# Halving the node blocks of the first layer: block starts, seen-epochs, hand-off buffers and the step timetable around them

A Trainium2 kernel in Tile, reviewed for correctness before it was run.

## The reference

~~~python
import numpy as np
import jax
import jax.numpy as jnp
def _softmax(x, axis=-1):
    return jax.nn.softmax(x, axis=axis)
def _gelu(x):
    return jax.nn.gelu(x, approximate=True)
def _silu(x):
    return jax.nn.silu(x)
def _sigmoid(x):
    return jax.nn.sigmoid(x)
def _layernorm(x, axis=-1, eps=1e-05):
    m = jnp.mean(x, axis=axis, keepdims=True)
    v = jnp.var(x, axis=axis, keepdims=True)
    return (x - m) / jnp.sqrt(v + eps)
def _scatter_add(tgt, idx, src, axis=0):
    return tgt.at[idx].add(src)
def _segment_sum(src, seg, n):
    return jax.ops.segment_sum(src, seg, n)
kernel_name = 'mk_gnn_resnorm_d1_gnn_r8_82d4e1'
def setup_inputs(seed: int=0):
    np.random.seed(seed)
    _w = jnp.asarray
    def _rec_inputs():
        import jax
        import jax.numpy as jnp
        _gk = jax.random.key(seed)
        x = -0.000202 + 1 * jax.random.normal(jax.random.fold_in(_gk, 1), (12500, 128), jnp.float32)
        src = jax.random.randint(jax.random.fold_in(_gk, 2), (200000,), 0, 12500, jnp.int32)
        dst = jax.random.randint(jax.random.fold_in(_gk, 3), (200000,), 0, 12500, jnp.int32)
        _o = jnp.argsort(dst, stable=True)
        src = src[_o]
        dst = dst[_o]
        edge_attr_42 = 0.000171677 + 1.0001 * jax.random.normal(jax.random.fold_in(_gk, 11), (200000, 42), jnp.float32)
        edge_weight = jax.random.uniform(jax.random.fold_in(_gk, 13), (200000,), jnp.float32, 0.0, 0.999998)
        node_vec = jax.random.uniform(jax.random.fold_in(_gk, 14), (12500,), jnp.float32, 0.0, 0.999994)
        return (x, src, dst, edge_attr_42, edge_weight, node_vec)
    x, src, dst, edge_attr_42, edge_weight, node_vec = _rec_inputs()
    def _L0_gnn_setup():
        import jax, jax.numpy as jnp
        import numpy as np
        NODE_EMB_DIM = 16
        NUM_REL = 10
        def _rgcn_layer(x, src, dst, edge_type, w_rel, root, bias):
            N = x.shape[0]
            seg = dst * NUM_REL + edge_type
            xs = x[src]
            sums = jax.ops.segment_sum(xs, seg, num_segments=N * NUM_REL)
            cnt = jax.ops.segment_sum(jnp.ones(seg.shape, x.dtype), seg, num_segments=N * NUM_REL)
            mean = (sums / jnp.maximum(cnt, 1.0)[:, None]).reshape(N, NUM_REL, -1)
            return jnp.einsum('nrd,rdo->no', mean, w_rel) + x @ root + bias
        key = jax.random.key(seed)
        ks = jax.random.split(key, 10)
        N, E, C = (6250, 100000, 128)
        s = 1.0 / np.sqrt(C).astype(np.float32)
        x = jax.random.normal(ks[0], (N, C), jnp.float32)
        last_update = jax.random.uniform(ks[1], (N,), jnp.float32)
        t = jax.random.uniform(ks[2], (E,), jnp.float32)
        msg = jax.random.normal(ks[3], (E, 2 * NODE_EMB_DIM + NUM_REL), jnp.float32)
        w_rel1 = jax.random.normal(ks[4], (NUM_REL, C, C), jnp.float32) * s
        root1 = jax.random.normal(ks[5], (C, C), jnp.float32) * s
        b1 = jnp.zeros((C,), jnp.float32)
        w_rel2 = jax.random.normal(ks[6], (NUM_REL, C, C), jnp.float32) * s
        root2 = jax.random.normal(ks[7], (C, C), jnp.float32) * s
        b2 = jnp.zeros((C,), jnp.float32)
        edge_index = jax.random.randint(ks[8], (2, E), 0, N, dtype=jnp.int32)
        return dict(x=x, last_update=last_update, t=t, msg=msg, w_rel1=w_rel1, root1=root1, b1=b1, w_rel2=w_rel2, root2=root2, b2=b2, edge_index=edge_index)
    _L0_gnn_all = _L0_gnn_setup()
    _L0_gnn_in = {k: v for k, v in _L0_gnn_all.items() if k in ('w_rel1', 'root1', 'b1', 'w_rel2', 'root2', 'b2')}
    del _L0_gnn_all
    return {'x': x, 'src': src, 'dst': dst, 'edge_attr_42': edge_attr_42, 'edge_weight': edge_weight, 'node_vec': node_vec, 'L0_gnn_w_rel1': _L0_gnn_in['w_rel1'], 'L0_gnn_root1': _L0_gnn_in['root1'], 'L0_gnn_b1': _L0_gnn_in['b1'], 'L0_gnn_w_rel2': _L0_gnn_in['w_rel2'], 'L0_gnn_root2': _L0_gnn_in['root2'], 'L0_gnn_b2': _L0_gnn_in['b2']}
def reference(x, src, dst, edge_attr_42, edge_weight, node_vec, L0_gnn_w_rel1, L0_gnn_root1, L0_gnn_b1, L0_gnn_w_rel2, L0_gnn_root2, L0_gnn_b2):
    import jax
    import jax.numpy as jnp
    def _L0_gnn_ref(x, last_update, t, msg, w_rel1, root1, b1, w_rel2, root2, b2, edge_index):
        import jax, jax.numpy as jnp
        import numpy as np
        NODE_EMB_DIM = 16
        NUM_REL = 10
        def _rgcn_layer(x, src, dst, edge_type, w_rel, root, bias):
            N = x.shape[0]
            seg = dst * NUM_REL + edge_type
            xs = x[src]
            sums = jax.ops.segment_sum(xs, seg, num_segments=N * NUM_REL)
            cnt = jax.ops.segment_sum(jnp.ones(seg.shape, x.dtype), seg, num_segments=N * NUM_REL)
            mean = (sums / jnp.maximum(cnt, 1.0)[:, None]).reshape(N, NUM_REL, -1)
            return jnp.einsum('nrd,rdo->no', mean, w_rel) + x @ root + bias
        src, dst = (edge_index[0], edge_index[1])
        edge_type = jnp.argmax(msg[:, NODE_EMB_DIM:-NODE_EMB_DIM], axis=1).astype(jnp.int32)
        h = jax.nn.relu(_rgcn_layer(x, src, dst, edge_type, w_rel1, root1, b1))
        return _rgcn_layer(h, src, dst, edge_type, w_rel2, root2, b2)
    edge_index = jnp.stack([src, dst])
    x = _layernorm(x + _L0_gnn_ref(x, node_vec, edge_weight, edge_attr_42, L0_gnn_w_rel1, L0_gnn_root1, L0_gnn_b1, L0_gnn_w_rel2, L0_gnn_root2, L0_gnn_b2, edge_index), axis=-1)
    return x
_drawn_inputs = setup_inputs
def setup_inputs(seed=0):
    import zlib
    import numpy as np
    out = dict(_drawn_inputs(seed))
    spreads = {'L0_gnn_b1': (0.0, 0.1), 'L0_gnn_b2': (0.0, 0.386)}
    factors = {}
    for name, (base, spread) in spreads.items():
        noise = np.random.default_rng([zlib.crc32(name.encode()), seed]).standard_normal(out[name].shape)
        drawn = base * np.exp(spread * noise) if base else spread * noise
        out[name] = jnp.asarray(drawn.astype(out[name].dtype))
    for name, factor in factors.items():
        out[name] = (out[name] * factor).astype(out[name].dtype)
    return out
~~~

## The kernel before

This version passed the check below.

Parts that the change does not touch are left out, as marked.

~~~python
from contextlib import ExitStack
import concourse.bass as bass
import concourse.tile as tile
from concourse import bass_isa, mybir
from concourse.bass import ds
from concourse.masks import make_identity
from concourse._compat import with_exitstack
F32 = mybir.dt.float32
BF16 = mybir.dt.bfloat16
I32 = mybir.dt.int32
AF = mybir.ActivationFunctionType
ALU = mybir.AluOpType
AX = mybir.AxisListType
PSUM = bass.MemoryType.PSUM
DRAM = bass.MemoryType.DRAM
DVE = mybir.EngineType.DVE
SP = mybir.EngineType.SP
P = 128
NREL = 10
EMB = 16
RS = 32
WN = 12
KW = NREL * WN
WZ = 48
WMAX = 120
SPREAD = 128
G = 16
QB = 4
GB = 7
OB = 6
GQ = 8
GB2 = 8
AHEAD = 2
BEHIND = 2
LAND = 2
DB = 8
Q = 32
L = 40
CT = 128
YB = 512
RN = 2 * YB
RW = RN + WMAX
RT = 11
REACH = 560
SIGMAS = 4.25
KSEEN = (1, 21)
SPLIT = 63
LEAD = 40
LAST = 40
READY = 6
LOW = 1 << 13
TOPN = (1 << 14) - 1
OFF = 80
W = 128
GT = 125
EPS = 1e-5
FAR = 1 << 20
@with_exitstack
def rgcn_resnorm_kernel(ctx: ExitStack, tc: tile.TileContext, x, src, dst, attr, w_rel1, root1, b1,
                        w_rel2, root2, b2, out):
    nc = tc.nc
    N, C = x.shape
    E = src.shape[0]
    D = attr.shape[1]
    CE = CT * P
    NT = -(-E // P)
    NCH = -(-NT // CT)
    parts = [(t, min(QB, NT - t)) for t in range(0, NT, QB)]
    NPT = len(parts)
    CP = CT // QB
    NPAD = N + W
    starts = list(range(0, N - YB - 2 * P, YB))
    starts += list(range(starts[-1] + YB, N, P))
    lap = N // RN * RN
    assert lap in starts
    NBLK = len(starts)
    ranges = [[(a, b - a) for a, b in zip(starts, starts[1:] + [N])]]
    def done_after(k):
        if k == NBLK - 1:
            return NT
        f = starts[k + 1] / N
# ... lines 82 to 85 left out
    HALF = NT * P - E
    STEP = P * N // E
    assert STEP * E == P * N and C == P and E % GT == 0 and 0 < HALF < P and NT % CT and parts[-1][1] > 1
    assert all(s % P == 0 for s in starts)
    assert all(done_after(k) * STEP + OFF < starts[k] + RN for k in range(NBLK) if done_after(k) < NT)
    assert all(N <= starts[k] + RN for k in range(NBLK) if done_after(k) == NT)
    def finished_in(k):
        return -(-done_after(k) // QB) - 1 + BEHIND
    K0, K1 = KSEEN
    NR = (NT - QB * (finished_in(K0) + READY)) // RT
    T0 = NT - RT * NR
    ER = RT * P
    assert NR <= P and T0 <= 2 * CT and ER < 2048 and 2048 * LOW <= 1 << 24
    epochs = []
    for k in range(K0, K1 + 1):
        r = max(0, -(-(QB * (finished_in(k) + READY) - T0) // RT))
        assert r < NR and (not epochs or epochs[-1][1] < r)
        epochs.append((k, r))
    rows_of = [(k, r, (epochs + [(0, NR)])[i + 1][1]) for i, (k, r) in enumerate(epochs)]
    first_seen = {k: T0 + RT * r for k, r in epochs}
    def table_of(t):
        e = max(i for i, (_, r) in enumerate(epochs) if T0 + RT * r <= t)
# ... lines 108 to 133 left out
    for l, (a, last) in enumerate(((0, SPLIT), (SPLIT, NR))):
# ... lines 135 to 147 left out
        if not l:
            UX = slots // P
    NT2 = slots // P
    def floor_of(t):
        return starts[sum(done_after(k) <= t for k in range(NBLK - 1))]
    def bounds(t):
        return max(0, t * STEP - OFF, floor_of(t)), min(N - 1, t * STEP + OFF)
    def bounds2(u):
        return nodes_at(u, extent[u >= UX])
    def width2(u):
        w = row_width(rows_at(u, extent[u >= UX])[1])
        assert w <= WMAX
        return w
    const = ctx.enter_context(tc.tile_pool(name="const", bufs=1))
    dram = ctx.enter_context(tc.tile_pool(name="dram", bufs=1, space=DRAM))
    fin = ctx.enter_context(tc.tile_pool(name="fin", bufs=1))
    small = ctx.enter_context(tc.tile_pool(name="small", bufs=2))
    ps_f = ctx.enter_context(tc.tile_pool(name="ps_f", bufs=2, space=PSUM))
    hD = dram.tile([N, C], F32, name="hD")
    hT = dram.tile([C, N], F32, name="hT")
    XH = [dram.tile([N, 2 * C], F32, name=f"XH{i}") for i in range(2)]
    T2 = dram.tile([C, N], F32, name="T2")
    KD = dram.tile([1, L + NT * P + L], F32, name="KD")
    CN = dram.tile([1, NT * P], F32, name="CN")
    counts = dram.tile([RS, NPAD], F32, name="counts")
    fast = ctx.enter_context(ExitStack())
    keep = fast.enter_context(tc.tile_pool(name="keep", bufs=1))
    rows_ = fast.enter_context(tc.tile_pool(name="rows", bufs=2))
    gpool = fast.enter_context(tc.tile_pool(name="gpool", bufs=GB))
    dpool = fast.enter_context(tc.tile_pool(name="dpool", bufs=OB))
    first_layer = ExitStack()
    ps_z = first_layer.enter_context(tc.tile_pool(name="ps_z", bufs=5, space=PSUM))
    ps_c = first_layer.enter_context(tc.tile_pool(name="ps_c", bufs=1, space=PSUM))
    prep = first_layer.enter_context(tc.tile_pool(name="prep", bufs=1))
    eqp = first_layer.enter_context(tc.tile_pool(name="eqp", bufs=2))
    ident = const.tile([P, P], F32, name="ident")
    make_identity(nc, ident)
    idxE = keep.tile([P, NT], I32, name="idxE")
    keyE = keep.tile([P, NT], F32, name="keyE")
    wE = keep.tile([P, NT], F32, name="wE")
    cc = keep.tile([P, 2, NREL, RW], F32, name="cc")
# ... lines 189 to 200 left out
    def early(c, ins):
        if c < 1:
            tc.keep_in_program_order(ins)
            if first_index:
                tc.add_manual_dep(ins.ins, first_index.ins.name, behind, reason="the first gather waits for it")
        return ins
    def later(ins):
        for f in ahead:
            tc.add_manual_dep(ins.ins, f.ins.name, behind, reason="the first counts wait for it")
    def turned(t, c, shift=0):
# ... lines 211 to 213 left out
        pt = ps_f.tile([P, YB], F32, name="pf")
        nc.tensor.transpose(pt[:, :p], t[:p], ident[:p, :p])
        return pt, t0, p
    def to_edges(to, at, c):
        pt, t0, p = at
        return early(c, nc.vector.tensor_copy(to[:, t0:t0 + p], pt[:, :p]))
    def sources_in(c):
        p = chunk_rows(c)
        s_i = prep.tile([P, P], I32, name="s_i")
        rows_from(s_i, src, c, 0, P)
        return s_i
    def sources_turned(c, s_i):
        p = chunk_rows(c)
        s_f = prep.tile([P, P], F32, name="s_f")
        early(c, nc.vector.tensor_copy(s_f[:p], s_i[:p]))
        return turned(s_f, c)
    def sources(c):
# ... lines 231 to 233 left out
    columns = const.tile([P, W], F32, name="columns")
# ... lines 235 to 237 left out
    pads = const.tile([P, L + 1], I32, name="pads")
    nc.gpsimd.iota(pads, pattern=[[1, L + 1]], base=FAR, channel_multiplier=0)
    lane = const.tile([P, P], F32, name="lane")
    nc.gpsimd.iota(lane, pattern=[[1, P]], base=0, channel_multiplier=P,
                   allow_small_or_imprecise_dtypes=True)
    even = keep.tile([NCH, CT], F32, name="even")
    nc.gpsimd.iota(even, pattern=[[STEP, CT]], base=0, channel_multiplier=STEP * CT,
                   allow_small_or_imprecise_dtypes=True)
    place = const.tile([P, 1], F32, name="place")
    nc.gpsimd.iota(place, pattern=[[0, 1]], base=0, channel_multiplier=1, allow_small_or_imprecise_dtypes=True)
    low = const.tile([P, 1], F32, name="low")
    nc.gpsimd.iota(low, pattern=[[0, 1]], base=16 * (STEP * T0 - OFF), channel_multiplier=16 * STEP * RT,
                   allow_small_or_imprecise_dtypes=True)
    riota = const.tile([P, NREL], F32, name="riota")
    nc.vector.tensor_scalar(riota, iota[:, :NREL], -1.0, float(NREL), op0=ALU.mult, op1=ALU.add)
    bank = ps_c.tile([P, YB], F32, name="bank")
    at = [0]
    def in_bank(n):
        at[0] += n
        assert at[0] <= YB
        return bank[:, at[0] - n:at[0]]
    iotaP, riotaP, topP, kpP = in_bank(KW), in_bank(NREL), [in_bank(Q), in_bank(Q)], in_bank(P + 2 * L)
    nc.vector.tensor_copy(iotaP, columns[:, :KW])
    nc.vector.tensor_copy(riotaP, riota)
    identb = const.tile([P, P], BF16, name="identb")
    nc.vector.tensor_copy(identb, ident)
    eps = const.tile([P, 1], F32, name="eps")
    nc.vector.memset(eps, EPS)
    own = const.tile([P, P], F32, name="own")
# ... lines 267 to 270 left out
    fl = const.tile([P, 1], F32, name="fl")
    nc.vector.memset(fl, 0.0)
    negs = const.tile([1, HALF], F32, name="negs")
# ... lines 274 to 276 left out
    flag_i = const.tile([1, 1], I32, name="flag_i")
    b_i = keep.tile([NCH, CT], I32, name="b_i")
# ... lines 279 to 283 left out
    def places():
        off = keep.tile([NCH, CT], F32, name="off")
        early(0, nc.vector.tensor_tensor(off, b_i, even, op=ALU.subtract))
        b_f = keep.tile([NCH, CT], F32, name="b_f")
        lows = keep.tile([NCH, CT], F32, name="lows")
        early(0, nc.vector.memset(lows, 0.0))
        for size in (YB, P):
            for k in range(NBLK - 1):
                if done_after(k) < NT and starts[k + 1] - starts[k] == size:
                    early(0, nc.vector.scalar_tensor_tensor(lows, even, STEP * done_after(k) - 0.5, lows,
                                                            op0=ALU.is_gt, op1=ALU.add))
            if size == YB:
                early(0, nc.vector.tensor_scalar(lows, lows, float(YB // P), None, op0=ALU.mult))
        early(0, nc.vector.tensor_scalar(lows, lows, float(P), None, op0=ALU.mult))
        early(0, nc.vector.tensor_scalar(b_f, off, float(OFF), -float(OFF), op0=ALU.min, op1=ALU.max))
        early(0, nc.vector.tensor_tensor(b_f, b_f, even, op=ALU.add))
        early(0, nc.vector.tensor_tensor(b_f, b_f, lows, op=ALU.max))
        early(0, nc.vector.tensor_tensor(lows, b_i, lows, op=ALU.is_lt))
        early(0, nc.vector.tensor_scalar(b_i, b_f, 0.0, float(N - 1), op0=ALU.max, op1=ALU.min))
        early(0, nc.vector.tensor_scalar(b_i, b_i, RN - 1, None, op0=ALU.bitwise_and))
        nc.vector.tensor_tensor(off, off, off, op=ALU.mult)
        nc.vector.tensor_scalar(off, off, float(OFF) ** 2 + 0.5, None, op0=ALU.is_gt)
        nc.vector.tensor_tensor(off, off, lows, op=ALU.max)
        worst = keep.tile([NCH, 1], F32, name="worst")
        nc.vector.tensor_reduce(worst, off, axis=AX.X, op=ALU.max)
        nc.vector.tensor_tensor(fl[:NCH], fl[:NCH], worst, op=ALU.max)
    seen_below = keep.tile([P, 1], F32, name="seen_below")
    rooms = keep.tile([P, 3], F32, name="rooms")
    some = keep.tile([P, 1], F32, name="some")
    def more(to, r, by):
        nc.vector.tensor_scalar(some, place, r - 0.5, float(by), op0=ALU.is_gt, op1=ALU.mult)
        nc.vector.tensor_tensor(to, to, some, op=ALU.add)
    def row_limits():
        nc.vector.memset(seen_below, float(starts[K0 + 1]))
        for i in range(3):
            nc.vector.memset(rooms[:, i:i + 1], float(groups[0][2 + i]))
        was_k, was = starts[K0 + 1], groups[0]
        for (k, r, _), now in zip(rows_of[1:], groups[1:]):
            more(seen_below, r, starts[k + 1] - was_k)
            for i in range(3):
                more(rooms[:, i:i + 1], r, now[2 + i] - was[2 + i])
            was_k, was = starts[k + 1], now
    NC2 = -(-NT2 // P)
    reach_of = [keep.tile([P, NC2], F32, name=f"reach{i}") for i in range(2)]
    first_of = keep.tile([P, 1], F32, name="first_of")
    high = keep.tile([P, 1], F32, name="high")
    def tile_limits():
        u = keep.tile([P, NC2], F32, name="u")
# ... lines 332 to 355 left out
    def weights_in():
        for l, (wr, ro, bi) in enumerate(((w_rel1, root1, b1), (w_rel2, root2, b2))):
            t = const.tile([P, NREL, C], F32, name=f"w{l}")
            later(nc.sync.dma_start(t, wr.rearrange("r d o -> d r o")))
            wsb.append(t)
            t = const.tile([P, C], F32, name=f"root{l}")
            later(nc.sync.dma_start(t, ro))
            rsb.append(t)
            t = const.tile([P, 1], F32, name=f"b{l}")
            later(nc.sync.dma_start(t, bi.rearrange("(c o) -> c o", o=1)))
            bsb.append(t)
    def argmax(c, ty, v, p, n, pool, ri, top):
        early(c, nc.vector.tensor_reduce(top[:p], v, axis=AX.X, op=ALU.max))
        eq = pool.tile([P, n, NREL], F32, name="eq")
        nc.vector.tensor_tensor(eq[:p], v, top[:p, :, None].to_broadcast([p, n, NREL]), op=ALU.is_equal)
# ... lines 371 to 373 left out
    def attributes_in(c, q):
        p = chunk_rows(c)
        n = p - 1 if c == NCH - 1 else p
        m = prep.tile([P, Q * D], F32, name=f"m{q % 2}")
# ... lines 378 to 383 left out
    def types_in(c):
        p = chunk_rows(c)
        last = c == NCH - 1
        d_i = prep.tile([P, P + L + 1], I32, name="d_i")
# ... lines 388 to 394 left out
        return d_i, prep.tile([P, P], F32, name="ty"), [attributes_in(c, q) for q in range(2)]
# ... lines 396 to 401 left out
    def types_out(c, got):
# ... lines 403 to 406 left out
        d_f = prep.tile([P, P + L + 1], F32, name="d_f")
        early(c, nc.vector.tensor_copy(d_f[:p], d_i[:p]))
        k = prep.tile([P, P], F32, name="k")
        nc.vector.scalar_tensor_tensor(k[:p], d_f[:p, :P], 16.0, ty[:p], op0=ALU.mult, op1=ALU.add)
# ... lines 411 to 415 left out
    def keys_turned(c, got, d_f):
        p = chunk_rows(c)
        key = prep.tile([P, P], F32, name="key")
# ... lines 419 to 421 left out
    def checked(c, d_f):
        p = chunk_rows(c)
        bad = prep.tile([P, P], F32, name="bad")
        far = prep.tile([P, P], F32, name="far")
# ... lines 426 to 428 left out
        f = prep.tile([P, 2], F32, name="f")
# ... lines 430 to 438 left out
    def keys_in(c):
        t0, p, n = window_of(c)
        kh = prep.tile([P, P + 2 * L], F32, name="kh")
# ... lines 442 to 447 left out
    def same(c, kh, d):
        p = window_of(c)[1]
        R = P + L
        if d == 1:
            nc.vector.tensor_copy(kpP[:p], kh[:p])
        eq = eqp.tile([P, DB, R], BF16, name="eqb")
# ... lines 454 to 456 left out
    def summed_up(c, eq, d, pc):
        p = window_of(c)[1]
        R = P + L
        if d == 1:
            pc = ps_f.tile([P, 4, P], F32, name="pf")
# ... lines 462 to 466 left out
    def weights_turned(c, held):
        t0, p, n = window_of(c)
        pc = held.pop()
        cn = prep.tile([P, P], F32, name="cn")
        wp = prep.tile([P, P], F32, name="wp")
# ... lines 472 to 483 left out
    def prepared(c):
# ... lines 485 to 519 left out
        weights_out(c, at)
    def block(k):
        n0, n = ranges[-1][k]
        return n0, n, [(t, min(P, n - t * P)) for t in range(-(-n // P))]
    def rows_dma(sb, dr, k, store):
        n0, n, _ = block(k)
        full = n // P
        pairs = []
# ... lines 528 to 533 left out
    zero = const.tile([P, YB], F32, name="zero")
    def rows_in(k):
        last = "e" if k == len(ranges[-1]) - 1 else ""
        xb = fin.tile([P, len(block(k)[2]) if last else 4, C], F32, name="xb" + last)
        rows_dma(xb, x, k, False)
        return xb
    def features_in(k, l, xb):
        n0, n, subs = block(k)
        last = "e" if k == len(ranges[-1]) - 1 else ""
        fT = fin.tile([P, (len(subs) if last else 4) * P], F32, name="fT" + last)
# ... lines 544 to 546 left out
        pt = ps_f.tile([P, YB], F32, name="pf")
# ... lines 548 to 551 left out
    def summed(fT, k, l):
        n0, n, subs = block(k)
        po = ps_f.tile([P, YB], F32, name="pf")
        nc.tensor.matmul(po[:, :n], rsb[l], fT[:, :n], start=True, stop=False)
        nc.tensor.matmul(po[:, :n], ident, acc[:, n0:n0 + n], start=False, stop=True)
        return shifted(po, k, l)
    def shifted(po, k, l):
        n = block(k)[1]
        tail = {NBLK - 1: "e", NBLK - 2: "d"}.get(k, "")
        a = fin.tile([P, P if tail else YB], F32, name="a" + tail)
        nc.scalar.activation(a[:, :n], po[:, :n], AF.Identity if l else AF.Relu, bias=bsb[l])
        return a
    def block_rows(a, k, l):
        n0, n, subs = block(k)
        pr = ps_f.tile([P, 4, C], F32, name="pf")
        for t, h in subs:
            nc.tensor.transpose(pr[:h, t, :], a[:, t * P:t * P + h], ident)
        if not l:
            nc.sync.dma_start(hT[:, n0:n0 + n], a[:, :n])
            hb = fin.tile([P, 4, C], F32, name="hb")
            for p, s in spans(k):
                nc.scalar.activation(hb[:p, s], pr[:p, s], AF.Copy)
            rows_dma(hb, hD, k, True)
        return pr
    def spans(k):
        n = block(k)[1]
        return [(p, slice(a, b)) for p, a, b in ((P, 0, n // P), (n % P, n // P, -(-n // P))) if p and b > a]
    def normed(k, xb, pr):
        v = fin.tile([P, 4, C], F32, name="v")
        mv = small.tile([P, 4, 2], F32, name="mv")
        rstd = small.tile([P, 4], F32, name="rstd")
        _, n, subs = block(k)
        for p, s in spans(k):
            nc.vector.tensor_tensor(v[:p, s], pr[:p, s], xb[:p, s], op=ALU.add)
        for t, h in subs:
            st = small.tile([P, nc.vector.BN_STATS_DIM], F32, name="st")
# ... lines 588 to 592 left out
        o = fin.tile([P, 4, C], F32, name="o")
# ... lines 594 to 597 left out
    HELD = "clamped to a node on the chip"
    def cleared(l, k, h):
        n0, n, _ = block(k)
        o = n0 % RN
        H = NREL // 2
        nc.scalar.activation(cc[:, l, h * H:(h + 1) * H, o:o + n], zero[:, None, :n].to_broadcast([P, H, n]), AF.Copy)
    def folded(ls, k, w):
        if block(k)[0] % RN or not k:
            return
        s, e = cc[:, ls, :, :w], cc[:, ls, :, RN:RN + w]
        nc.vector.tensor_tensor(s, s, e, op=ALU.add)
        nc.vector.memset(e, 0.0)
    def projected(k, l, last, po=None, more=True, ring=None):
        n0, n, _ = block(k)
        o = n0 % RN
        if po is None:
            po = ps_f.tile([P, YB], F32, name="pf")
# ... lines 615 to 619 left out
        return po
    def stored(hb, b, k):
        rows_dma(hb, XH[b][:, C:], k, True)
    def gathered(g, j, table, idx, n):
        nc.gpsimd.indirect_dma_start(out=g[:, j * C:(j + n) * C], out_offset=None, in_=table,
# ... lines 625 to 628 left out
    def ones(keys, cols, n, w):
        oh = dpool.tile([P, YB], F32, name="oh")
# ... lines 631 to 657 left out
    class Later:
# ... lines 659 to 662 left out
        def run(self, t):
            while True:
                now = [d for d in self.due if d[0] <= t]
                if not now:
                    return
                for d in now:
                    self.due.remove(d)
                    d[1](t)
        def job(self, t, g, unit):
            def step(t):
                wait = next(g, None)
# ... lines 674 to 676 left out
    ALL, ONE, TWO = slice(0, 2), slice(0, 1), slice(1, 2)
    END = 1 << 30
# ... lines 679 to 687 left out
    def layer_1():
        todo = Later()
        done = 0
        zps, ohs, xbs, fTs = {}, {}, {}, {}
        offs, row = None, None
        big = [k for k in range(NBLK) if block(k)[1] == YB]
        def finish(k, t):
            if k < NBLK - 2:
                todo.run(END)
            if k not in fTs:
                xbs[k] = rows_in(k)
                fTs[k] = features_in(k, 0, xbs[k])
            u = QB if t < NT else 0
            folded(ALL, k, WN)
            po = [projected(k, 0, (rsb[0], fTs[k]))]
            both = starts[k + 1] > bounds(T0)[0] if k + 1 < NBLK else True
            reused = starts[k] + RN < N
            assert not reused or t + 7 * u <= (starts[k] + RN - OFF - WN) // STEP
            def rows_out(_):
                a = po.pop()
                a = fin_a.setdefault(k, shifted(a, k, 0))
                pr = ps_f.tile([P, 4, C], F32, name="pf")
                n0, n, subs = block(k)
                for i, h in subs:
                    nc.tensor.transpose(pr[:h, i, :], a[:, i * P:i * P + h], ident)
                po.append(pr)
            def rows_kept(_):
                pr = po.pop()
                hb = fin.tile([P, 4, C], F32, name="hb")
                for p, s in spans(k):
                    nc.scalar.activation(hb[:p, s], pr[:p, s], AF.Copy)
                rows_dma(hb, hD, k, True)
                if k <= K1:
                    first = 0 if k <= K0 else (k - K0) % 2
                    stored(hb, first, k)
                    if k < K1:
                        assert k <= K0 or t >= first_seen[k - 1]
                        when = t + 8 * QB if k < K0 else first_seen[k] + 2 * QB
                        todo_late.append((when, lambda t: stored(hb, 1 - first, k)))
            def second(_):
                po.append(projected(k, 1, (rsb[1], fin_a.pop(k)), more=both))
            def second_kept(_):
                n0, n, _ = block(k)
                p2 = po.pop()
                t2 = fin.tile([P, YB], F32, name="v")
                nc.scalar.activation(t2[:, :n], p2[:, :n], AF.Identity, bias=bsb[1])
                nc.sync.dma_start(T2[:, n0:n0 + n], t2[:, :n])
            todo.at(t + u, rows_out)
            todo.at(t + (1 if k == NBLK - 2 else 2) * u, rows_kept)
            if reused:
                todo.at(t + 2 * u, lambda t: cleared(0, k, 0))
                todo.at(t + 3 * u, lambda t: cleared(0, k, 1))
            if k < NBLK - 1:
                todo.at(t + (9 if k >= NBLK - 3 else 3) * u, second)
                todo.at(t + (9 if k >= NBLK - 3 else 5) * u, second_kept)
            else:
                todo.run(t)
                todo.run(END)
                todo.at(t, second)
                todo.at(t, second_kept)
            if both:
                w = 10 if k >= NBLK - 3 else 6
                todo.at(t + w * u, lambda t: cleared(1, k, 0))
                todo.at(t + (w + 1) * u, lambda t: cleared(1, k, 1))
            if k + 1 < NBLK - 1:
                def fetch(t):
                    xbs[k + 1] = rows_in(k + 1)
                def turn(t):
                    n0, n, subs = block(k + 1)
                    pt = ps_f.tile([P, YB], F32, name="pf")
                    for i, h in subs:
                        nc.tensor.transpose(pt[:, i * P:i * P + h], xbs[k + 1][:h, i, :], ident[:h, :h])
                    po.append(pt)
                def turned_kept(t):
                    n0, n, subs = block(k + 1)
                    pt = po.pop()
                    fTs[k + 1] = fin.tile([P, 4 * P], F32, name="fT")
                    nc.scalar.activation(fTs[k + 1][:, :n], pt[:, :n], AF.Copy)
                todo.at(t + u, fetch)
                w = 2 if k == NBLK - 3 else 5
                todo.at(t + w * u, turn)
                todo.at(t + (w + 1) * u, turned_kept)
        fin_a = {}
        todo_late = []
        xbs[0] = rows_in(0)
        fTs[0] = features_in(0, 0, xbs[0])
        jobs = Later()
        for c in range(1, NCH):
            jobs.job(max(0, (c - 1) * CP - 3) * QB, prepared(c), QB)
        jobs.job(8 * QB, tile_limits(), 2 * QB)
        for b in range(2):
            for i, a in enumerate(range(0, N, 2 * YB)):
                n = i + b * 13
                jobs.at((1 + n * 3 // 2 if n < 22 else 1 + n * 2) * QB, lambda t, b=b, a=a: table_rows(b, a))
        for i, a in enumerate(range(0, NREL * RW, YB)):
            def wipe(t, a=a):
                m = min(YB, NREL * RW - a)
                nc.scalar.activation(cc[:, 1].rearrange("p r n -> p (r n)")[:, a:a + m], zero[:, :m], AF.Copy)
            jobs.at((2 + i) * QB, wipe)
        for p in range(-AHEAD, NPT + BEHIND):
            if p + AHEAD < NPT:
# ... lines 789 to 794 left out
            if p < 0:
                continue
            t = p * QB
            if p < NPT:
                t0, n = parts[p]
                plain = t0 + n <= T0
                if not plain or p % 2 == 0:
                    g = gpool.tile([P, GQ * C], F32, name="g")
                slot = [p % 2 * QB + j if plain else 2 * j for j in range(n)]
                for j in range(n):
                    i = t0 + j
# ... lines 806 to 811 left out
            if p == NPT - CP // 4:
                xbs[NBLK - 1] = rows_in(NBLK - 1)
                fTs[NBLK - 1] = features_in(NBLK - 1, 0, xbs[NBLK - 1])
            def products(g, oh, slot):
                t0, n = parts[p]
                zps[p] = [ps_z.tile([P, YB], F32, name="zp") for _ in range(0, n, 2)]
# ... lines 818 to 823 left out
            def sums():
# ... lines 825 to 829 left out
                if t0 % CT == 0:
                    row = rows_.tile([1, CT], I32, name="row")
# ... lines 832 to 838 left out
                del zps[q]
                while done < NBLK and t0 + n >= done_after(done):
                    finish(done, t)
                    done += 1
            if p < NPT - 1:
                products(*made)
            jobs.run(t)
            sums()
            if p == NPT - 1:
                products(*made)
            made = None
            todo.run(t)
            for d in [d for d in todo_late if d[0] <= t]:
                todo_late.remove(d)
                d[1](t)
        todo.run(END)
        assert not todo_late and not jobs.due
    if NCH > 1:
        sources(1)
# ... lines 858 to 872 left out
        pc = summed_up(0, same(0, kh, d), d, pc)
    weights_out(0, weights_turned(0, [pc]))
    places()
    row_limits()
    weights_in()
    in_order = ExitStack()
    in_order.enter_context(tc.manual_schedule())
    layer_1()
    first_layer.close()
    comp = fast.enter_context(tc.tile_pool(name="comp", bufs=1))
    ps_m = fast.enter_context(tc.tile_pool(name="ps_m", bufs=1, space=PSUM))
    ps_y = fast.enter_context(tc.tile_pool(name="ps_y", bufs=3, space=PSUM))
    idxB = comp.tile([P, NT2], I32, name="idxB")
    keyB = comp.tile([P, NT2], F32, name="keyB")
    wB = comp.tile([P, NT2], F32, name="wB")
    rowB = comp.tile([1, NT2], I32, name="rowB")
    spread = comp.tile([P, NREL], F32, name="spread")
    nc.vector.tensor_scalar(spread, columns[:, :NREL], float(SPREAD), None, op0=ALU.mult)
    mask = ps_m.tile([P, 3 * YB], I32, name="go")
# ... lines 892 to 894 left out
    packed = comp.tile([P, -(-NT2 // P), 2 * P], F32, name="packed")
    def brought_together(ready, first):
        EW = P + ER
# ... lines 898 to 902 left out
        A, X, Y, K, S, V, Z = (spans_[n] for n in "AXYKSVZ")
# ... lines 904 to 916 left out
        tri, wide = flat[:, at:at + P], flat[:, at + P:at + P + NREL * WZ].rearrange("p (r n) -> p r n", n=WZ)
        assert at + P + NREL * WZ <= NREL * RW
        yield 1
        nc.vector.tensor_tensor(wide, spread[:, :, None].to_broadcast([P, NREL, WZ]),
# ... lines 921 to 932 left out
        for a in range(0, RT, 4):
            pt = ps_f.tile([P, YB], F32, name="pf")
# ... lines 935 to 953 left out
        f = comp.tile([P, 4], F32, name="fB")
# ... lines 955 to 957 left out
        po = ps_f.tile([P, YB], F32, name="pf")
# ... lines 959 to 967 left out
        start = comp.tile([P, 4], I32, name="start")
# ... lines 969 to 976 left out
        go, gl = mask[:NR, :EW - KW], Z.bitcast(I32)
        assert 64 < KW < P
        for s in range(11):
            m = 1 << s
# ... lines 981 to 1006 left out
        for c in range(0, WMAX, WZ):
# ... lines 1008 to 1010 left out
            tables[c, WZ] = t
        assert WMAX * NREL <= ER
        n = -(-NT2 // P)
        assert sorted(first) == list(range(n))
        hots = [t[:, :EW].rearrange("r (c t) -> r c t", t=P) for t in (X, Y)]
        both = bass.AP(A.tensor, A.offset, [A.ap[0], [far, 2], [1, EW]])
        def put(i, c):
            u0, u1 = c * P, min(NT2, c * P + P) - 1
            p = u1 + 1 - u0
            m = max(-(-(P - 1 + cap_of[r]) // P) for r in range(rows_at(u0, extent[u0 >= UX])[0], rows_at(u1, extent[u1 >= UX])[1] + 1))
            assert m * P <= EW
            o = WMAX * NREL + i * (EW // P)
            assert o + EW // P <= EW - KW
            qc = mask[:, o:o + EW // P].bitcast(F32)
            nc.vector.tensor_scalar(qc[:NR, :m], columns[:NR, :m], f[:NR, 3:4], -float(u0), op0=ALU.add, op1=ALU.add)
# ... lines 1026 to 1028 left out
            pp = ps_f.tile([P, YB], F32, name="pf")
# ... lines 1030 to 1051 left out
    def listed(c):
# ... lines 1053 to 1055 left out
        li = comp.tile([P, P], I32, name="li")
        s_f = comp.tile([P, P], F32, name="bs_f")
        nc.vector.tensor_copy(li[:p], la[:p])
        si = comp.tile([P, P], I32, name="si")
        nc.vector.tensor_scalar(si[:p], li[:p], 7, None, op0=ALU.arith_shift_right)
        nc.vector.tensor_scalar(s_f[:p], si[:p], float(N - 1), None, op0=ALU.min)
        ps = ps_f.tile([P, YB], F32, name="pf")
        nc.tensor.transpose(ps[:, :p], s_f[:p], ident[:p, :p])
        ki = comp.tile([P, P], I32, name="ki")
        dn = comp.tile([P, P], F32, name="dn")
        nc.vector.tensor_copy(ki[:p], lk[:p])
        nc.vector.tensor_scalar(si[:p], ki[:p], 4, None, op0=ALU.arith_shift_right)
        b = comp.tile([P, 4], F32, name="bB")
        bi = comp.tile([P, 1], I32, name="biB")
# ... lines 1070 to 1084 left out
        key = comp.tile([P, P], F32, name="keyb")
# ... lines 1086 to 1088 left out
        pk = ps_f.tile([P, YB], F32, name="pf")
        nc.tensor.transpose(pk[:, :p], key[:p], ident[:p, :p])
        v = comp.tile([P, P], F32, name="vB")
# ... lines 1092 to 1098 left out
        w = comp.tile([P, P], F32, name="wb")
# ... lines 1100 to 1104 left out
        pw = ps_f.tile([P, YB], F32, name="pf")
# ... lines 1106 to 1109 left out
    def flagged():
        pf = ps_f.tile([P, YB], F32, name="pf")
        nc.tensor.transpose(pf[0:1, :P], fl, ident)
        flag_f = const.tile([1, 1], F32, name="flag_f")
        nc.vector.tensor_reduce(flag_f, pf[0:1, :P], axis=AX.X, op=ALU.max)
        nc.vector.tensor_copy(flag_i, flag_f)
    def layer_2():
# ... lines 1117 to 1126 left out
        walks = [units(0, UX), units(UX, NT2)]
        bunches = [(0, False, t, min(QB, T0 - t), WN, 0, WN) for t in range(0, T0, QB)]
        def work(us):
            return sum(n * (w * (NREL + 7) + 100) for _, _, n, w, _, _ in us)
        def taken_in_turns(mean):
            rest = [list(walk) for walk in walks]
            order = []
            while sum(us[0][2] for us in order) < LEAD:
# ... lines 1135 to 1139 left out
            owed = 0.0
            while rest[0] or rest[1]:
                l = 1 if rest[1] and (not rest[0] or owed >= 0) else 0
                if l and not rest[0]:
                    return None
# ... lines 1145 to 1152 left out
        NB = len(bunches)
# ... lines 1154 to 1156 left out
        NG = issued[-1]
# ... lines 1158 to 1165 left out
        laps = x_last // RN * RN
        ends = [list(range(0, 4 * RN, YB)) + list(range(4 * RN, laps, YB // 2)) + [laps, laps + (x_last - laps) // 2, x_last, shared[1]],
                [shared[0], shared[1]] + list(range(-(-shared[1] // RN) * RN, 11 * RN + YB, YB // 2)) + list(range(11 * RN + YB, N, YB)) + [N]]
        ranges.append([])
        walk_of, clear = [], []
        for l in range(2):
            for a, b in zip(ends[l], ends[l][1:]):
                assert 0 < b - a <= YB and a // RN == (b - 1) // RN
                ranges[-1].append((a, b - a))
                walk_of.append(l)
# ... lines 1176 to 1178 left out
        final = partial - 1
        assert ranges[-1][final][0] + ranges[-1][final][1] == shared[1]
        def done_at(k):
            n0, n = ranges[-1][k]
            return 1 + max(p for p, b in enumerate(bunches) if b[0] == walk_of[k] and (reaches[p][0] < n0 + n))
        def free_until(k):
            n0 = ranges[-1][k][0]
            p = next((p for p, b in enumerate(bunches) if b[0] == walk_of[k] and reaches[p][1] > n0 + RN), NB)
            return issued[p]
        todo, jobs = Later(), Later()
        xbs, fTs = {}, {}
        turn_of = [[k for k in range(NB2) if walk_of[k] == l] for l in range(2)]
        def fetched(k):
            if k in fTs:
                return
            n0, n, subs = block(k)
            tail = "e" if walk_of[k] or k == final else ""
            if k != partial:
                assert k != final or partial in ended
                xbs[k] = (comp if tail else fin).tile([P, 4, C], F32, name="xb" + tail)
                rows_dma(xbs[k], x, k, False)
            fTs[k] = (comp if tail else fin).tile([P, 4 * P], F32, name="fT" + tail)
            nc.sync.dma_start(fTs[k][:, :n], T2[:, n0:n0 + n])
        def finish(k, i):
            todo.run(END)
            fetched(k)
            ring = 1 - walk_of[k]
            n0, n, subs = block(k)
            u = (1 if n > YB * 5 // 8 else 0.7) if i < NG else 0
            folded(slice(ring, ring + 1), k, max([b[6] for b, (lo, hi) in zip(bunches, reaches)
# ... lines 1209 to 1219 left out
            def turn(_):
                a = fin.tile([P, YB], F32, name="a")
# ... lines 1222 to 1226 left out
                pr = ps_f.tile([P, 4, C], F32, name="pf")
# ... lines 1228 to 1234 left out
            by = free_until(k) if clear[k] else END
            assert i < by, (k, i, by)
            todo.at(min(i + 6 * u, by), turn)
            if clear[k]:
                todo.at(min(i + 8 * u, by), lambda i: cleared(ring, k, 0))
# ... lines 1240 to 1249 left out
        AH, BE = 4, 2
# ... lines 1251 to 1255 left out
        for p in range(-AH, NB + BE):
# ... lines 1257 to 1269 left out
            if p < NB:
                l, second, t0, n, w, c, whole = bunches[p]
                oh = ohs.pop(p)
                zp = zps[p] = ps_y.tile([P, YB], F32, name="zp")
                if not c:
                    for j in range(n):
                        if made % GQ == 0:
                            g = gpool.tile([P, GQ * C], F32, name="g")
# ... lines 1278 to 1294 left out
            if q >= 0:
                l, second, t0, n, w, c, whole = bunches[q]
                assert not l or "ring" in ready
                for j in range(n):
                    t = t0 + j
                    if (second, t) not in offs:
# ... lines 1301 to 1304 left out
                        else:
                            m = min(GB2, T0 - t)
                            if t % CT == 0:
                                row = rows_.tile([1, CT], I32, name="row")
# ... lines 1309 to 1329 left out
    gp = ctx.enter_context(tc.tile_pool(name="gp", bufs=2))
    ga = ctx.enter_context(tc.tile_pool(name="ga", bufs=1))
    gps = ctx.enter_context(tc.tile_pool(name="gps", bufs=1, space=PSUM))
    acc = ga.tile([P, NPAD], F32, name="acc")
# ... lines 1334 to 1336 left out
    def relations(ty, dt):
        o = gp.tile([P, RS], dt, name="rel" + ("b" if dt == BF16 else "f"))
        nc.vector.tensor_scalar(o, iota[:, :RS], ty, None, op0=ALU.is_equal)
        return o
    def each_tile(before, stages):
        with tc.For_i(0, E, GT) as e:
            d_i = gp.tile([P, 1], I32, name="gd_i")
            nc.sync.dma_start(d_i[:GT], dst[ds(e, GT)].rearrange("(e o) -> e o", o=1))
            a = gp.tile([P, 1, D], F32, name="ga")
            nc.sync.dma_start(a[:GT, 0], attr[ds(e, GT), :])
            ty = gp.tile([P, 1], F32, name="gty")
            nc.vector.memset(ty, 0.0)
            argmax(2, ty[:GT], a[:GT, :, EMB:EMB + NREL], GT, 1, gp, riota,
                   gp.tile([P, 1], F32, name="gtop"))
            d = gp.tile([P, 1], F32, name="gd")
            mx = gp.tile([P, 2], F32, name="gmx")
# ... lines 1353 to 1357 left out
            gm = gp.tile([P, 2], F32, name="gm")
            nc.gpsimd.partition_all_reduce(gm, mx, P, bass_isa.ReduceOp.max)
            base = gp.tile([P, 1], F32, name="gbase")
            nc.vector.tensor_scalar(base, gm[:, 1:2], -1.0, 0.0, op0=ALU.mult, op1=ALU.max)
            nc.vector.tensor_scalar(base, base, float(N - 1), None, op0=ALU.min)
            bw = gp.tile([P, 2], I32, name="gbw")
            nc.vector.tensor_copy(bw[:, 0:1], base)
            nc.vector.tensor_tensor(d, d, base, op=ALU.subtract)
            span = gp.tile([P, 1], F32, name="gspan")
# ... lines 1367 to 1375 left out
            for body, after in stages:
                dw = gp.tile([P, 1], F32, name="gdw")
# ... lines 1378 to 1383 left out
    def g_count(d, rel, off):
        oh = gp.tile([P, W], BF16, name="gohb")
        nc.vector.tensor_scalar(oh, iota, d, None, op0=ALU.is_equal)
        pc = gps.tile([P, W], F32, name="gpc")
        nc.tensor.matmul(pc[:RS], rel, oh, start=True, stop=True)
        nc.vector.tensor_tensor(acc[:RS, ds(off, W)], acc[:RS, ds(off, W)], pc[:RS], op=ALU.add)
    def g_before(table):
        def before(e, ty):
            rel = relations(ty, F32)
            pt = gps.tile([P, P], F32, name="gpt")
            nc.tensor.transpose(pt[:RS], rel, ident)
            relT = gp.tile([RS, P], F32, name="grelT")
            nc.scalar.activation(relT, pt[:RS], AF.Copy)
            v = gp.tile([P, 1], F32, name="gv")
            nc.vector.memset(v, 0.0)
            s_i = gp.tile([P, 1], I32, name="gs_i")
            nc.sync.dma_start(s_i[:GT], src[ds(e, GT)].rearrange("(e o) -> e o", o=1))
            g = gp.tile([P, C], F32, name="gg")
# ... lines 1402 to 1406 left out
    def g_look(d, st, off):
        relT, v = st[:2]
        cw = gp.tile([RS, W], F32, name="gcw")
        nc.sync.dma_start(cw, counts[:, ds(off, W)])
        pl = gps.tile([P, W], F32, name="gpl")
        nc.tensor.matmul(pl, relT, cw, start=True, stop=True)
        junk = gp.tile([P, W], F32, name="gjunk")
        part = gp.tile([P, 1], F32, name="gpart")
        nc.vector.scalar_tensor_tensor(junk, iota, d, pl, op0=ALU.is_equal, op1=ALU.mult, accum_out=part)
        nc.vector.tensor_tensor(v, v, part, op=ALU.add)
    def g_messages(l):
        def messages(st):
# ... lines 1419 to 1421 left out
            pm = gps.tile([P, C], F32, name="gpm")
            for r in range(NREL):
                vr = gp.tile([P, 1], F32, name="gvr")
                nc.vector.tensor_scalar(vr, ty, float(r), v, op0=ALU.is_equal, op1=ALU.mult)
                gr = gp.tile([P, C], F32, name="ggr")
                nc.vector.tensor_scalar(gr, g, vr, None, op0=ALU.mult)
                pt = gps.tile([P, P], F32, name="gpt")
                nc.tensor.transpose(pt, gr, ident)
                gT = gp.tile([P, P], F32, name="ggT")
                nc.scalar.activation(gT, pt, AF.Copy)
                nc.tensor.matmul(pm, gT, wsb[l][:, r, :], start=(r == 0), stop=(r == NREL - 1))
            ms = gp.tile([P, C], F32, name="gms")
# ... lines 1434 to 1436 left out
    def g_add(d, ms, off):
        oh = gp.tile([P, W], F32, name="gohf")
        nc.vector.tensor_scalar(oh, iota, d, None, op0=ALU.is_equal)
        pc = gps.tile([P, W], F32, name="gpc")
# ... lines 1441 to 1455 left out
_INS = ["x", "src", "dst", "edge_attr_42", "L0_gnn_w_rel1", "L0_gnn_root1", "L0_gnn_b1", "L0_gnn_w_rel2",
        "L0_gnn_root2", "L0_gnn_b2"]
def kernel(**inputs):
# ... lines 1459 to 1465 left out
    for name in _INS:
        a = _np.ascontiguousarray(inputs[name])
        arrays[f"in_{name}_dram"] = a
        args.append(nc.dram_tensor(f"in_{name}_dram", a.shape, _mybir.dt.from_np(a.dtype), kind="ExternalInput").ap())
    shape = _np.shape(inputs["x"])
    args.append(nc.dram_tensor("out_0_dram", shape, _mybir.dt.float32, kind="ExternalOutput").ap())
# ... lines 1472 to 1476 left out
~~~

## The change

The first layer now finishes nodes in blocks of 256 instead of 512, so that finished rows of h reach the combined x|h tables sooner. More second-layer work can then ride on the first layer's gathers. KSEEN moves to (3, 43) so the first and last visible rows stay at 1024 and 11264, with 41 epochs in place of 21. The row buffer becomes two half-size ones, some per-block steps move one part earlier, and the row limits are computed inside the layer-1 loop instead of before it.

~~~diff
--- before.py
+++ after.py
@@ -42,9 +42,10 @@
 RW = RN + WMAX
 RT = 11
 REACH = 560
 SIGMAS = 4.25
-KSEEN = (1, 21)
+BN = 2 * P
+KSEEN = (3, 43)
 SPLIT = 63
 LEAD = 40
 LAST = 40
 READY = 6
@@ -68,10 +69,10 @@
     parts = [(t, min(QB, NT - t)) for t in range(0, NT, QB)]
     NPT = len(parts)
     CP = CT // QB
     NPAD = N + W
-    starts = list(range(0, N - YB - 2 * P, YB))
-    starts += list(range(starts[-1] + YB, N, P))
+    starts = list(range(0, N - YB - 2 * P, BN))
+    starts += list(range(starts[-1] + BN, N, P))
     lap = N // RN * RN
     assert lap in starts
     NBLK = len(starts)
     ranges = [[(a, b - a) for a, b in zip(starts, starts[1:] + [N])]]
@@ -286,15 +287,15 @@
         early(0, nc.vector.tensor_tensor(off, b_i, even, op=ALU.subtract))
         b_f = keep.tile([NCH, CT], F32, name="b_f")
         lows = keep.tile([NCH, CT], F32, name="lows")
         early(0, nc.vector.memset(lows, 0.0))
-        for size in (YB, P):
+        for size in (BN, P):
             for k in range(NBLK - 1):
                 if done_after(k) < NT and starts[k + 1] - starts[k] == size:
                     early(0, nc.vector.scalar_tensor_tensor(lows, even, STEP * done_after(k) - 0.5, lows,
                                                             op0=ALU.is_gt, op1=ALU.add))
-            if size == YB:
-                early(0, nc.vector.tensor_scalar(lows, lows, float(YB // P), None, op0=ALU.mult))
+            if size == BN:
+                early(0, nc.vector.tensor_scalar(lows, lows, float(BN // P), None, op0=ALU.mult))
         early(0, nc.vector.tensor_scalar(lows, lows, float(P), None, op0=ALU.mult))
         early(0, nc.vector.tensor_scalar(b_f, off, float(OFF), -float(OFF), op0=ALU.min, op1=ALU.max))
         early(0, nc.vector.tensor_tensor(b_f, b_f, even, op=ALU.add))
         early(0, nc.vector.tensor_tensor(b_f, b_f, lows, op=ALU.max))
@@ -322,8 +323,9 @@
             more(seen_below, r, starts[k + 1] - was_k)
             for i in range(3):
                 more(rooms[:, i:i + 1], r, now[2 + i] - was[2 + i])
             was_k, was = starts[k + 1], now
+            yield 1
     NC2 = -(-NT2 // P)
     reach_of = [keep.tile([P, NC2], F32, name=f"reach{i}") for i in range(2)]
     first_of = keep.tile([P, 1], F32, name="first_of")
     high = keep.tile([P, 1], F32, name="high")
@@ -567,9 +569,9 @@
         for t, h in subs:
             nc.tensor.transpose(pr[:h, t, :], a[:, t * P:t * P + h], ident)
         if not l:
             nc.sync.dma_start(hT[:, n0:n0 + n], a[:, :n])
-            hb = fin.tile([P, 4, C], F32, name="hb")
+            hb = fin.tile([P, 2, C], F32, name=f"hb{k % 2}")
             for p, s in spans(k):
                 nc.scalar.activation(hb[:p, s], pr[:p, s], AF.Copy)
             rows_dma(hb, hD, k, True)
         return pr
@@ -689,9 +691,8 @@
         todo = Later()
         done = 0
         zps, ohs, xbs, fTs = {}, {}, {}, {}
         offs, row = None, None
-        big = [k for k in range(NBLK) if block(k)[1] == YB]
         def finish(k, t):
             if k < NBLK - 2:
                 todo.run(END)
             if k not in fTs:
@@ -710,19 +711,19 @@
                 n0, n, subs = block(k)
                 for i, h in subs:
                     nc.tensor.transpose(pr[:h, i, :], a[:, i * P:i * P + h], ident)
                 po.append(pr)
-            def rows_kept(_):
+            def rows_kept(now):
                 pr = po.pop()
-                hb = fin.tile([P, 4, C], F32, name="hb")
+                hb = fin.tile([P, 2, C], F32, name=f"hb{k % 2}")
                 for p, s in spans(k):
                     nc.scalar.activation(hb[:p, s], pr[:p, s], AF.Copy)
                 rows_dma(hb, hD, k, True)
                 if k <= K1:
                     first = 0 if k <= K0 else (k - K0) % 2
                     stored(hb, first, k)
                     if k < K1:
-                        assert k <= K0 or t >= first_seen[k - 1]
+                        assert k <= K0 or now + QB >= first_seen[k - 1]
                         when = t + 8 * QB if k < K0 else first_seen[k] + 2 * QB
                         todo_late.append((when, lambda t: stored(hb, 1 - first, k)))
             def second(_):
                 po.append(projected(k, 1, (rsb[1], fin_a.pop(k)), more=both))
@@ -738,16 +739,16 @@
                 todo.at(t + 2 * u, lambda t: cleared(0, k, 0))
                 todo.at(t + 3 * u, lambda t: cleared(0, k, 1))
             if k < NBLK - 1:
                 todo.at(t + (9 if k >= NBLK - 3 else 3) * u, second)
-                todo.at(t + (9 if k >= NBLK - 3 else 5) * u, second_kept)
+                todo.at(t + (9 if k >= NBLK - 3 else 4) * u, second_kept)
             else:
                 todo.run(t)
                 todo.run(END)
                 todo.at(t, second)
                 todo.at(t, second_kept)
             if both:
-                w = 10 if k >= NBLK - 3 else 6
+                w = 10 if k >= NBLK - 3 else 5
                 todo.at(t + w * u, lambda t: cleared(1, k, 0))
                 todo.at(t + (w + 1) * u, lambda t: cleared(1, k, 1))
             if k + 1 < NBLK - 1:
                 def fetch(t):
@@ -763,9 +764,9 @@
                     pt = po.pop()
                     fTs[k + 1] = fin.tile([P, 4 * P], F32, name="fT")
                     nc.scalar.activation(fTs[k + 1][:, :n], pt[:, :n], AF.Copy)
                 todo.at(t + u, fetch)
-                w = 2 if k == NBLK - 3 else 5
+                w = 2 if k == NBLK - 3 else 4
                 todo.at(t + w * u, turn)
                 todo.at(t + (w + 1) * u, turned_kept)
         fin_a = {}
         todo_late = []
@@ -774,8 +775,9 @@
         jobs = Later()
         for c in range(1, NCH):
             jobs.job(max(0, (c - 1) * CP - 3) * QB, prepared(c), QB)
         jobs.job(8 * QB, tile_limits(), 2 * QB)
+        jobs.job(9 * QB, row_limits(), 2 * QB)
         for b in range(2):
             for i, a in enumerate(range(0, N, 2 * YB)):
                 n = i + b * 13
                 jobs.at((1 + n * 3 // 2 if n < 22 else 1 + n * 2) * QB, lambda t, b=b, a=a: table_rows(b, a))
@@ -872,9 +874,8 @@
     for d in range(1, L + 1, DB):
         pc = summed_up(0, same(0, kh, d), d, pc)
     weights_out(0, weights_turned(0, [pc]))
     places()
-    row_limits()
     weights_in()
     in_order = ExitStack()
     in_order.enter_context(tc.manual_schedule())
     layer_1()
~~~

## The check

The check is the build for the chip, then a run in the instruction-level simulator with its race detector on. The run must end, and the outputs must be finite and agree with the reference within bounds. The ways it can end:

A. it passes
B. a data race: two accesses to the same memory (SBUF, PSUM or DRAM) that nothing orders, a PSUM bank conflict among them
C. a semaphore race: a wait that different increments can meet, or an increment or clear that is not ordered with a wait and can change what the wait sees
D. deadlock or hang: instructions wait on each other for ever, whether the build finds the cycle, the simulator stops, or the run times out
E. NaN or inf turns up in an output or on the way
F. wrong values: finite, but they differ from the reference by more than the check allows
G. a read of memory that was never written or still holds another tile's data, or an access out of bounds
H. the build refuses the kernel: no space, an operand or instruction that the hardware rules do not allow, or a check of the builder such as low-precision accumulation
I. the chip stops the program with an error

## The review, before the run

Sizes: NT = 1563, STEP = 8, 391 parts. `starts` has 46 steps of 256 (0..11520) and then 11776..12416 by 128, so NBLK = 52 and lap 12288 is still in `starts`. The body of `done_after` is not shown. It is taken as E·f plus 4.25 sigma, and the result below holds for any margin from 1 to 1024 edges.

**Epochs.** finished_in(3) = 35, so NR = 127 and T0 = 166, as before. For k = 4, finished_in = 43 and r = ceil((196−166)/11) = 3. Hence `first_seen[4]` = 199. Under the old blocks the second epoch began with r = 6, at tile 232. r still rises strictly and ends at 117 < 127, so the epoch asserts hold.

**XH tables (least trust).** Block k goes first to table 0 if `k <= K0` and to table `(k - K0) % 2` after that, so epoch 0 reads XH[0] and epoch 1 reads XH[1]. From T0 on, each gather takes a 2C-wide row of XH, because slots become `2 * j`. XH[1] must therefore hold all N rows before tile 199 is gathered.

The fill is `jobs.at((1 + n * 3 // 2 if n < 22 else 1 + n * 2) * QB, ... table_rows(b, a))` with n = i + 13b, and it is unchanged. For b = 1 the last chunks are n = 22, 23, 24, 25 at t = 180, 188, 196, 204. They cover rows from 9216, 10240, 11264 and 12288.

Part 49 (tiles 196..199) is gathered no later than iteration t = 196, ahead of `jobs.run(t)` in that iteration. Tile 199 thus reads XH[1] before rows 11264..12499 are written. Tiles 200..207 read it before rows 12288..12499 are written, since iteration t = 204 also gathers first.

Sources are uniform. About 128·1236/12500 ≈ 13 edges of tile 199 hit unwritten rows, and about 17 more do in the next eight tiles. The old start of 232 left 28 tiles of slack.

Tile cannot repair this. The write follows the read in program order, so only a write-after-read edge exists. The gathered NaN rows enter the one-hot matmul, where 0·NaN spreads over the window, then into `cc`, h and the output.

**Second doubt on XH[1].** Block 0 now finishes at t = 40, so its second store `t + 8 * QB` runs at 72, before `table_rows(1, 0)` at 80. The old order was 104 after 80. If `table_rows` also blanks the h columns of its first chunk, block 0 is lost in the odd epochs.

**Relaxed assert.** With `now` = 4·fin(k)+8 and first_seen[k−1] ≤ 4·fin(k−1)+34, spacings of 7 or 8 parts satisfy `now + QB >= first_seen[k - 1]`. The gathers of the old epoch have then all been issued. Safe.

**hb0/hb1.** A buffer is written at t+8 and last read near first_seen[k]+8, about t+32..45. Its next write is near t+72. Safe. In `block_rows`, two column groups suffice for 256-wide blocks; the fallback's ranges are not shown, a small risk.

**PSUM `pf`, two slots.** The finish chain holds one tile at a time: po, pr, p2, pt. At t+4u `second_kept` was added before `turn`, so the pop order from `po` is right. A job's held tile takes the other slot. Safe as far as shown.

**Ring clearing.** `cleared(1, …)` at 5u and 6u follows the read by `second` at 3u. The t+7u assert has a wide margin: starts/8+76 against starts/8+116. Folding still happens on multiples of 1024. Safe.

**row_limits as a job.** It has 40 steps from t = 36, every 8 tiles, and ends near 350. `some` is written and read with no yield between. Its results appear to be needed only when second-layer edges are gathered together. Safe.

**places().** BN//P = 2 units per large block and 1 per small block is consistent with `starts`. Safe.

The late fill of XH[1] decides the outcome. Never-written bytes are NaN in the simulator, so non-finite values are the likeliest first sign; a refusal of the read itself is the alternative.

A 8%, B 3%, C 1%, D 5%, E 45%, F 13%, G 17%, H 7%, I 1%.

Forecast: E.

## The result

The version produced NaN or inf.

~~~text
NonfiniteError: XH1_72 has 6656 nan elements, 20.3125% of the runs that the gather moves
~~~

## The repair

A later version passed the same check. Against the failing version:

~~~diff
--- before.py
+++ after.py
@@ -773,20 +773,19 @@
         xbs[0] = rows_in(0)
         fTs[0] = features_in(0, 0, xbs[0])
         jobs = Later()
         for c in range(1, NCH):
             jobs.job(max(0, (c - 1) * CP - 3) * QB, prepared(c), QB)
         jobs.job(8 * QB, tile_limits(), 2 * QB)
         jobs.job(9 * QB, row_limits(), 2 * QB)
         for b in range(2):
             for i, a in enumerate(range(0, N, 2 * YB)):
-                n = i + b * 13
-                jobs.at((1 + n * 3 // 2 if n < 22 else 1 + n * 2) * QB, lambda t, b=b, a=a: table_rows(b, a))
+                jobs.at((1 + (2 * i + b) * 3 // 2) * QB, lambda t, b=b, a=a: table_rows(b, a))
         for i, a in enumerate(range(0, NREL * RW, YB)):
             def wipe(t, a=a):
                 m = min(YB, NREL * RW - a)
                 nc.scalar.activation(cc[:, 1].rearrange("p r n -> p (r n)")[:, a:a + m], zero[:, :m], AF.Copy)
             jobs.at((2 + i) * QB, wipe)
         for p in range(-AHEAD, NPT + BEHIND):
             if p + AHEAD < NPT:
                 t0, n = parts[p + AHEAD]
                 ohs[p + AHEAD] = ones(keyE[:, t0:t0 + n], iotaP, n, WN)
~~~

## Why

The fault lies between the changed `KSEEN = (3, 43)` with its 256-node blocks and an unchanged timetable:

`jobs.at((1 + n * 3 // 2 if n < 22 else 1 + n * 2) * QB, lambda t, b=b, a=a: table_rows(b, a))`, with `n = i + b * 13`.

**When XH[1] is filled.** The last chunks of `b = 1` are n = 22, 23, 24 and 25. They run at t = 180, 188, 196 and 204 and cover rows from 9216, 10240, 11264 and 12288.

**When XH[1] is first read.** `first_seen[k] = T0 + RT * r` follows the blocks.

- With 512-node blocks the second epoch had r = 6, first tile 232. The fill ended 28 tiles earlier.
- With 256-node blocks, block 4 has finished_in = 43 and r = ceil((196 − 166)/11) = 3, so the first tile is 199.

These figures assume a positive margin in the part of `done_after` that is not printed. The new first read comes before the fill ends. The write stands after the read in code order, so the read has nothing to wait for and finds DRAM that was never written.

**The message.** The table is XH1, the one first read in the second epoch. Then 6656 = 26 × 256 and 26/128 = 20.3125%, which is 26 whole rows of one 128-row gather of width 2C.

**The repair.** Its only change is the timetable `(1 + (2 * i + b) * 3 // 2) * QB`, which interleaves the two tables. The last chunk of XH[1] (i = 12, b = 1) now runs at (1 + 37) × 4 = 152, and that of XH[0] at 148. Both precede t = 164, where the printed loop handles the part that holds tile T0 = 166, from which the review has wide rows read. This is a cure: the data is written before any gather of it, and nothing is relaxed in the check. It keeps the 256-node blocks, KSEEN, hb0/hb1, the moved steps, the loosened assert and `row_limits` as a job. So none of those is wrong by itself as far as this check shows: the new blocks and KSEEN failed only together with the old timetable.

The same line also settles a second ordering. By the review's count, block 0 is stored into XH[1] at t = 72, while the failing version ran `table_rows(1, 0)` at 80; the repair runs it at 8. Whether `table_rows` overwrites the h columns is in lines left out, and the failing run stopped without testing it.

**Not settled.** The tool does not name the tile. Sources are uniform. With chunks 24 and 25 missing (1236 rows), about 13 bad rows are expected in a gather. With chunk 23 also missing (2260 rows), about 23 are expected. The observed 26 fits the second much better. Whether the failing gather stood before the fill at t = 188 in code order, earlier than the count above puts it, is not settled. The left-out lines of `done_after`, of the gather and of `table_rows` would decide this.

## On a chip

Yes, going by the code: the gather precedes the write of those table rows in code order, so it would fetch whatever the DRAM held, and those rows feed the sums. What fresh DRAM holds on a chip is not shown, so the result might be wrong finite values rather than NaN.

## The review in hindsight

The forecast was right, and so was the cause. The deciding step set a changed quantity against an unchanged one: "XH[1] must therefore hold all N rows before tile 199 is gathered", checked against fill times of 180, 188, 196 and 204. Noting that the old start of 232 "left 28 tiles of slack" explained why the earlier version passed.

One figure fits the run poorly. The review expected "about 128·1236/12500 ≈ 13 edges of tile 199" to hit unwritten rows, while the tool counted 26 rows in one gather. Whether one more chunk was missing is not settled. The review took the issue point and the margin of `done_after` from partly left-out code, and this did not affect the verdict.

The review followed the NaN through the one-hot matmul to the output, but the check stopped at the gather. Its second doubt, block 0's store at 72 before `table_rows(1, 0)` at 80, was not tested by the run; the repair removes that order too.

## What to carry to other kernels

When a change lets a consumer start earlier, list every producer of what it reads and compare the last write with the new first read in loop-trip numbers, especially producers timed by fixed constants that the change leaves alone. Work out the old slack as well, because a hand-made timetable may have been right only by that slack. An assert, for each of the two tables, that its last `table_rows` time lies before the iteration that first gathers from that table should have caught this at build (not run); by the figures above (204 against 232) it would still have admitted the earlier version.
